# A change to a kernel

A Trainium2 kernel in raw Bass for eight cores. Each change is traced through the code before it is run; then its result is given, and at the end why.

## The inputs

The reference program's inputs, by name, type and shape, before any split over the cores:

~~~text
x: float32 [8, 256, 128]
ctx_512: float32 [8, 1601, 64]
L0_xattn_Wq: float32 [128, 128]
L0_xattn_bq: float32 [128]
L0_xattn_Wk: float32 [64, 128]
L0_xattn_bk: float32 [128]
L0_xattn_Wv: float32 [64, 128]
L0_xattn_bv: float32 [128]
L0_xattn_Wo: float32 [128, 128]
L0_xattn_bo: float32 [128]
L0_ffn_gamma1: float32 [128]
L0_ffn_Wq: float32 [128, 128]
L0_ffn_bq: float32 [128]
L0_ffn_Wdown: float32 [128, 64]
L0_ffn_bdown: float32 [64]
L0_ffn_Wup: float32 [64, 256]
L0_ffn_bup: float32 [256]
L0_ffn_Wo: float32 [128, 128]
L0_ffn_bo: float32 [128]
L0_ffn_gamma2: float32 [128]
L0_ffn_Wg: float32 [128, 8]
L0_ffn_bg: float32 [8]
L0_ffn_We: float32 [8, 128, 128]
L1_xattn_Wq: float32 [128, 1024]
L1_xattn_Wk: float32 [64, 1024]
L1_xattn_Wv: float32 [64, 1024]
L1_xattn_Wo: float32 [1024, 128]
L1_xattn_bo: float32 [128]
L1_ffn_w1: float32 [512, 128]
L1_ffn_conv_w: float32 [512, 1, 3]
L1_ffn_conv_b: float32 [512]
L1_ffn_w2: float32 [128, 512]
L2_xattn_Wq: float32 [128, 128]
L2_xattn_bq: float32 [128]
L2_xattn_Wk: float32 [64, 128]
L2_xattn_bk: float32 [128]
L2_xattn_Wv: float32 [64, 128]
L2_xattn_bv: float32 [128]
L2_ffn_macro_w: float32 [128, 4]
L2_ffn_micro_w: float32 [4, 128, 2]
L2_ffn_gate_w: float32 [8, 128, 256]
L2_ffn_up_w: float32 [8, 128, 256]
L2_ffn_down_w: float32 [8, 256, 128]
L3_xattn_Wq: float32 [128, 128]
L3_xattn_Wkv: float32 [256, 64]
L3_xattn_Wo: float32 [128, 128]
L3_ffn_gate_w: float32 [32, 128]
L3_ffn_gate_bias: float32 [32]
L3_ffn_w_gate: float32 [32, 64, 128]
L3_ffn_w_up: float32 [32, 64, 128]
L3_ffn_w_down: float32 [32, 128, 64]
L3_ffn_sh_gate: float32 [128, 128]
L3_ffn_sh_up: float32 [128, 128]
L3_ffn_sh_down: float32 [128, 128]
~~~

## The kernel

This version passes the check below. Parts that the changes do not touch are left out, as marked.

~~~python
import math
from contextlib import ExitStack
import concourse.bass as bass
from concourse import mybir
F32 = mybir.dt.float32
F16 = mybir.dt.float16
BF16 = mybir.dt.bfloat16
ALU = mybir.AluOpType
ACT = mybir.ActivationFunctionType
AX = mybir.AxisListType
P = 128
CORES = 8
B, S, D, DC, LK = 1, 256, 128, 64, 1601
NT = B * S // P
QT = S // P
# ... lines 16 to 39 left out
        first = last = None
        for k, handle in enumerate(sorted(taken, key=lambda h: h.num)):
            first = handle.num if k == 0 or handle.num != last + 1 else first
            last = handle.num
            runs[first] = last
        for first, last in runs.items():
            nc.gpsimd.sem_clear(range(first, last + 1))
        nc.all_engine_barrier()
    def sem(n):
        handle = stack.enter_context(nc.semaphore(f"{name}_{n}"))
        taken.append(handle)
        return handle
    runs = {}
    stack.callback(clear)
    return sem
class Weights:
    def __init__(self, nc, stack, name, sources, views, room):
        self.tile, self.loads, self.each, start = {}, [], {}, 0
        self.nc, self.stack, self.name, self.sources = nc, stack, name, sources
        self.arrived = stack.enter_context(nc.semaphore(f"{name}_weights"))
        for n, src in sources.items():
            shape, parts = views.get(n, (src.shape, [tuple(slice(None) for _ in src.shape)]))
            words = math.prod(shape[1:])
            tile = room[0:shape[0], start:start + words]
            self.tile[n] = tile if len(shape) == 2 else tile.rearrange("p (a b) -> p a b", a=shape[1])
            self.loads += [(self.tile[n][part], src) for part in parts]
            start += words
        self.all = 16 * len(self.loads)
    def tiles(self, *names):
        return [self.tile[n] for n in names]
    def load_each(self, sp, *names):
        for n in names:
            self.each[n] = self.stack.enter_context(self.nc.semaphore(f"{self.name}_{n}_here"))
            sp.dma_start(self.tile[n], self.sources[n]).then_inc(self.each[n], 16)
    def load_part(self, sp, n, key, part):
        self.each[key] = self.stack.enter_context(self.nc.semaphore(f"{self.name}_{key}_here"))
        sp.dma_start(self.tile[n][:, part, :], self.sources[n][:, part, :]).then_inc(self.each[key], 16)
    def load(self, sp):
        for dst, src in self.loads:
# ... lines 79 to 87 stand in the diff
        self.nc, self.g, self.stats, self.xn = nc, g, sb("stats", [P, NT, 6]), sb("xn", [P, NT, D])
        self.stats_done, self.moments_done, self.std_done = sem("stats_done"), sem("moments_done"), sem("std_done")
        self.rstd_done, self.xn_done, self.turned, self.xnT_done = sem("rstd_done"), sem("xn_done"), sem("xn_turned"), sem("xnT_done")
    def by_vector(self, dve):
        nc, g, stats = self.nc, self.g, self.stats
        for t in range(NT):
            nc.vector.bn_stats(stats[:, t, :], g.x[:, t, :]).then_inc(self.stats_done, 1)
        for t in range(NT):
            dve.wait_ge(self.stats_done, t + 1)
            nc.vector.bn_aggr(g.mv[:, t, :], stats[:, t, :]).then_inc(self.moments_done, 1)
        dve.wait_ge(self.std_done, 1)
        nc.vector.reciprocal(g.rstd[:, :], g.std[:, :]).then_inc(self.rstd_done, 1)
        dve.wait_ge(self.rstd_done, 1)
        for t in range(NT):
            nc.vector.tensor_scalar(self.xn[:, t, :], g.x[:, t, :], g.mv[:, t, 0:1], g.rstd[:, t:t + 1], ALU.subtract, ALU.mult).then_inc(self.xn_done, 1)
    def root(self, act):
        nc, g = self.nc, self.g
        act.wait_ge(self.moments_done, NT)
        nc.scalar.activation(g.std[:, :], g.mv[:, :, 1], ACT.Sqrt, bias=g.cols[:, 0:1]).then_inc(self.std_done, 1)
    def turn(self, pe, bank):
        for t in range(NT):
            pe.wait_ge(self.xn_done, t + 1)
            self.nc.tensor.transpose(bank[:, t * P:(t + 1) * P], self.xn[:, t, :], self.g.ident[:, :]).then_inc(self.turned, 1)
    def turned_out(self, act, bank):
        act.wait_ge(self.turned, NT)
        self.nc.scalar.activation(self.g.xnT[:, 0, :], bank[:, 0:S], ACT.Copy).then_inc(self.xnT_done, 1)
class ExpertSplit:
    PARTS, RAW, MOST = 4, 3, 5
    def __init__(self, nc, g, stack, sem, name, w):
        self.nc = nc
        self.raw = [stack.enter_context(nc.sbuf_tensor(f"{name}_raw_w{k}", [P, self.MOST, P], F32)) for k in range(self.RAW)]
        self.jobs = []
        for parts, n in zip([*g.experts["w16"], [g.experts["sel"]]], ("wg", "wu", "wd", "sel")):
            rows_, chunks = w[n].shape[0], w[n].shape[1]
            for k in range(self.PARTS):
                self.jobs.append((w[n], rows_, slice(k * chunks // self.PARTS, (k + 1) * chunks // self.PARTS), parts))
# ... lines 124 to 149 left out
        before = [k for k in range(job) if len(self.jobs[k][3]) == 2]
# ... lines 151 to 158 left out
def small_attention(nc, g, name, w, ahead, scale, experts, first=None):
    H, DH, HG, W = 16, 8, 4, 32
    G, HV, MROW = H // HG, DH + 1, 0
    N = HG * P
    SB, MB, PB = 2, 3, 4
# ... lines 164 to 167 left out
    WIDTHS = [(0, 512), (512, 512), (1024, 512), (1536, LK - 1536)]
    TAIL = len(WIDTHS) - 1
    with ExitStack() as c:
        sem = semaphores(nc, c, name)
        sb = lambda n, s, d=F32: c.enter_context(nc.sbuf_tensor(f"{name}_{n}", s, d))
        pb = lambda n, s: c.enter_context(nc.psum_tensor(f"{name}_{n}", s, F32))
# ... lines 174 to 187 left out
        warm = sb("warm", [P, 1])
        split = ExpertSplit(nc, g, c, sem, name, experts)
        stage = sb("stage", [DC, LK]) if first else None
        ps_s, ps_m = [pb(f"ps_s{i}", [P, 2 * N]) for i in range(SB)], [pb(f"ps_m{i}", [P, 512]) for i in range(MB)]
        ps_o = pb("ps_o", [P, P])
# ... lines 193 to 213 left out
        timed += [(head - 3, dict(kind="Q1", g=0)), (head - 2.9, dict(kind="QD", g=0))]
# ... lines 215 to 225 left out
        for u in range(G * QT):
# ... lines 227 to 229 left out
            q2 = dict(kind="Q2", **f)
# ... lines 231 to 233 left out
            for i, (j, k) in enumerate(pieces):
                timed.append((window + i * KT / len(pieces), dict(kind="M", j=j, piece=k, first=i == 0, **f)))
# ... lines 236 to 246 left out
        incs = {"S": dict(qk=1, ex=1), "PV": dict(pv=1), "M": dict(mm=1, mr=1), "MF": dict(nm=1), "K": {}, "K0": {}, "KD": {}, "KW": {}, "WS": {}, "V": {}, "QA": {},
                "Q1": dict(mj=1, mf=1), "QD": {}, "Q2": dict(mj=1, mf=1),
                "A": dict(ac=1), "TA": {}, "T": dict(mj=1, mf=1, rc=1), "W": dict(mj=1, mf=1), "O": dict(mj=1, mf=1), "B": {}, "E": {}}
        plan = Plan(timed, incs, dict(qk=0, ex=0, pv=PB, mm=0, mr=0, nm=0, mj=0, mf=1, ac=0, rc=0))
        sides = {(op["kind"], op["u"]): op for op in plan.steps if op["kind"] == "Q2"}
        turns = [op for op in plan.steps if op["kind"] in ("S", "K", "V", "QA")]
        for i, op in enumerate(turns):
            op["slot"], op["prior"] = ps_s[i % SB], turns[i - SB] if i >= SB else None
# ... lines 255 to 266 left out
        lent = [op for op in plan.steps if op["kind"] in ("M", "Q1", "Q2", "T", "W", "O")]
        for i, op in enumerate(lent):
            op["bank"], op["before"] = ps_m[i % MB], lent[i - MB] if i >= MB else None
        turn_bank = ps_m[MB - 1]
        def bank_free(engine, op):
            before = op["before"]
            if before and before["kind"] == "M":
# ... lines 274 to 298 left out
        def _(pe):
# ... lines 300 to 317 left out
            def keep_busy(times, bank=ps_m[1]):
                for k in range(times):
                    nc.tensor.matmul(bank[:, 0:P], g.ones[:, :], g.ones[:, :], start=True, stop=True)
# ... lines 321 to 326 left out
            def turn_back(op, bank, groups):
                taken = g.ident[:, :].rearrange("p (h r) -> p h r", r=W)[:, :, 0:HV]
                for gg in groups:
                    r = nc.tensor.matmul(bank[:, gg * HG * HV:(gg + 1) * HG * HV].rearrange("p (h d) -> p h d", d=HV),
                                         acc[:, gg, op["q"] * P:(op["q"] + 1) * P], taken, start=True, stop=True)
                return r
            def emit(op):
# ... lines 334 to 344 left out
                elif k == "PV":
# ... lines 346 to 353 left out
                    for i, t in enumerate(CHUNKS[op["chunk"]]):
                        n = rows(t)
                        for j in range(HG):
                            h0 = (op["g"] * HG + j) * HV
                            r = nc.tensor.matmul(ps_o[W * j:W * j + HV, 0:P], v[0:n, t, h0:h0 + HV],
                                                 prob[0:n, m % PB, i * N + j * P:i * N + (j + 1) * P], start=t == 0, stop=t == KT - 1)
                    r.then_inc(pv, 1)
                elif k == "M":
# ... lines 362 to 372 left out
                    bank, (k0, n) = op["bank"], WIDTHS[op["piece"]]
                    if op["u"] == 0 and op["piece"] == 0:
                        keep_busy(1, bank)
                    for i in range(HG if op["piece"] == TAIL else 1):
                        r = nc.tensor.matmul(bank[:, i * n:(i + 1) * n], q16[:, op["g"], op["j"] + i, op["q"] * P:(op["q"] + 1) * P],
# ... lines 378 to 400 left out
                elif k == "TA":
                    bank_free(pe, op["last"])
                    pe.wait_ge(ac, (G - 1) * QT)
                    turn_back(op, op["last"]["bank"], range(G - 1))
                elif k in ("Q1", "Q2", "T", "W", "O"):
                    bank_free(pe, op)
                    pe.wait_ge(mf, at(op, "mf", 1))
                    if k == "Q1":
# ... lines 409 to 411 left out
                        r = nc.tensor.matmul(op["bank"][:, 0:S], wq[:, op["g"], :], g.xnT[:, 0, :], start=True, stop=True)
                    elif k == "Q2":
                        pe.wait_ge(nm, at(op, "nm"))
                        for j in range(HG):
                            r = nc.tensor.matmul(op["bank"][MROW:MROW + 1, j * P:(j + 1) * P], negm[:, op["par"], j:j + 1], g.ident16[:, :], start=True, stop=True)
                    elif k == "T":
                        pe.wait_ge(ac, op["u"] + 1)
                        r = turn_back(op, op["bank"], range(G) if op["u"] < G * QT - 1 else [G - 1])
                    elif k == "W":
                        r = nc.tensor.transpose(op["bank"][:, 0:P], on[:, op["q"], :], g.ident[:, :])
                    elif k == "O":
                        weights_here(pe, "wo")
                        r = nc.tensor.matmul(op["bank"][:, 0:D], onT[:, op["q"] * P:(op["q"] + 1) * P], wo[:, :], start=True, stop=True)
# ... lines 425 to 427 left out
        def _(act):
            if first:
# ... lines 430 to 432 left out
                nc.scalar.activation(warm[:, :], g.ones[:, 0:1], ACT.Sqrt)
# ... lines 434 to 469 left out
            def emit(op):
                k = op["kind"]
                if k == "S":
# ... lines 473 to 476 left out
                    nc.scalar.activation(prob[0:n, m % PB, 0:width], op["slot"][0:n, 0:width], ACT.Exp).then_inc(ex, 1)
# ... lines 478 to 492 left out
                elif k == "Q1":
                    act.wait_ge(mj, at(op, "mj"))
                    nc.scalar.activation(qneg[:, :], op["bank"][:, 0:S], ACT.Identity, bias=bqn[:, 0:1], scale=g.cols[:, 9:10]).then_inc(qx, 1)
                    nc.scalar.activation(qf[:, 0, :], op["bank"][:, 0:S], ACT.Identity, bias=bqs[:, 0:1], scale=g.cols[:, 1:2]).then_inc(mf, 1)
                elif k == "QA":
                    nc.scalar.activation(warm[:, :], g.cols[:, 0:1], ACT.Exp)
# ... lines 499 to 502 left out
                elif k == "Q2":
                    act.wait_ge(mj, at(op, "mj"))
                    nc.scalar.activation(q16[MROW:MROW + 1, op["g"], :, op["q"] * P:(op["q"] + 1) * P],
                                         op["bank"][MROW:MROW + 1, 0:N].rearrange("p (j q) -> p j q", j=HG), ACT.Copy).then_inc(mf, 1)
                elif k == "E":
                    split.round(act, op["job"])
                elif k == "A":
                    act.wait_ge(pv, at(op, "pv"))
                    nc.scalar.activation(acc[:, op["g"], op["q"] * P:(op["q"] + 1) * P], ps_o[:, 0:P], ACT.Copy).then_inc(ac, 1)
                    if op["u"] == G * QT - 1:
                        root_ready(nc, g)
                elif k == "W":
                    act.wait_ge(mj, at(op, "mj"))
                    nc.scalar.activation(onT[:, op["q"] * P:(op["q"] + 1) * P], op["bank"][:, 0:P], ACT.Copy).then_inc(mf, 1)
            plan.run(emit)
        @block.vector
        def _(dve):
            dve.sem_inc(mf, 1)
            nc.vector.memset(ps_o[:, :], 0.0).then_inc(out_zeroed, 1)
            if first:
                nc.vector.memset(g.ones[:, :], 1.0).then_inc(ones_made, 1)
# ... lines 524 to 556 left out
            def emit(op):
                k = op["kind"]
                if k == "M":
# ... lines 560 to 562 left out
                    bank, n = op["bank"], WIDTHS[op["piece"]][1]
                    if op["piece"] == TAIL:
                        nc.vector.reduce_max(mx[:, op["par"], :, TAIL], bank[:, 0:HG * n].rearrange("p (j n) -> p j n", n=n), AX.X).then_inc(mr, 1)
                    else:
                        nc.vector.reduce_max(mx[:, op["par"], op["j"], op["piece"]:op["piece"] + 1], bank[:, 0:n], AX.X).then_inc(mr, 1)
# ... lines 568 to 573 left out
                elif k == "MF":
                    dve.wait_ge(mr, at(op, "mr"))
                    if op["u"] >= 2:
                        dve.wait_ge(mj, at(sides["Q2", op["u"] - 2], "mj"))
# ... lines 578 to 582 left out
                elif k == "T":
                    dve.wait_ge(mj, at(op, "mj"))
                    heads = op["bank"][:, 0:H * HV].rearrange("p (h r) -> p h r", r=HV)
# ... lines 586 to 589 left out
                elif k == "O":
# ... lines 591 to 593 left out
                    nc.vector.tensor_tensor(g.x[:, op["q"], :], op["bank"][:, 0:D], g.x[:, op["q"], :], ALU.add).then_inc(mf, 1)
# ... lines 595 to 640 left out
                elif k == "E":
                    split.rest(pool, op["job"])
            plan.run(emit)
def wide_attention(nc, g, name, w, ahead, H, HG, DH, scale, combined, biased):
    G = H // HG
    C1 = DC + 1
    N = HG * S
    PAIR = 2 // HG
    PB, SB, MB = 8, 3, 3
    POOLED = 9
    SV = KT - POOLED + 1
    total = B * G
    with ExitStack() as c:
        sem = semaphores(nc, c, name)
        sb = lambda n, s, d=F32: c.enter_context(nc.sbuf_tensor(f"{name}_{n}", s, d))
        pb = lambda n, s: c.enter_context(nc.psum_tensor(f"{name}_{n}", s, F32))
        wq, wk, wv, bo = w.tiles("wq", "wk", "wv", "bo")
        wo = w.tile["wo"] if combined else None
        bq = w.tile["bq"] if biased else None
        wqk = sb("wqk", [P, H, P])
        bqk = sb("bqk", [1, P]) if biased else None
        wvo = sb("wvo", [P, G, D])
        k_a, k_b, v = g.ctx_a, g.ctx_b, g.ctx_v
        q_a, q_b = sb("q_a", [P, 4, N], F16), sb("q_b", [C1, 4, N], F16)
        mx, negm = sb("mx", [P, QT, HG, NP_]), sb("negm", [P, QT, HG], F16)
        prob = sb("prob", [P, PB, N])
        sum_p, sum_v = sb("sum_p", [P, 2, N]), sb("sum_v", [P, 2, N])
        acc = sb("acc", [P, S])
        warm = sb("warm", [P, 1])
        norm = LayerNorm(nc, g, c, sem, name)
        xbo, rec2 = sb("xbo", [P, S]), sb("rec2", [P, QT])
        ps_s, ps_m = [pb(f"ps_s{i}", [P, 512]) for i in range(SB)], [pb(f"ps_m{i}", [P, 512]) for i in range(MB)]
        ps_o, ps_w = pb("ps_o", [P, 512]), pb("ps_w", [P, 512])
        qk, ex, pv, mm, mr, nm = sem("scores"), sem("exped"), sem("pv"), sem("maxmm"), sem("maxed"), sem("negmax")
        mj, mf, qc = sem("side"), sem("side_free"), sem("q_cast")
# ... lines 676 to 682 stand in the diff
            window = base - KT - LEAD
            f = dict(s=s, g=s % G, par=s % 2, par4=s % 4)
            q1, q2 = dict(kind="Q1", **f), dict(kind="Q2", **f)
            timed += [(window - 4.5, dict(kind="F", **f)), (window - 4, q1), (window - 3, dict(kind="Q1D", **f)), (base - LEAD - 0.1, dict(kind="MF", **f)), (base - LEAD + 0.2, q2)]
            pieces = [(j, q, k) for j in range(HG) for k in range(NP_) for q in range(QT)]
            for i, (j, q, k) in enumerate(pieces):
                timed.append((window + i * KT / len(pieces), dict(kind="M", j=j, q=q, piece=k, first=i == 0, queries=q1, **f)))
            for t in range(KT):
                timed.append((base + t - 3, dict(kind="S", t=t, queries=q2, **f)))
                behind = t + 1 if PAIR == 2 and t % 2 == 0 and t < KT - 1 else t
                timed.append((base + behind + 0.4 + 0.01 * (t % 2), dict(kind="PV", t=t, **f)))
            timed += [(base + KT - 0.4, dict(kind="A", **f)), (base + KT + 1.9, dict(kind="C", **f)),
                      (base + KT + 7.6, dict(kind="N", **f)), (base + KT + 8.9, dict(kind="ND", **f))]
        timed += [(KT * total + 11, dict(kind="O", **f)), (KT * total + 12, dict(kind="OD", **f))]
        assert total == 1 and G == 1
        incs = {"S": dict(qk=1, ex=1), "PV": dict(pv=1), "M": dict(mm=1, mr=1), "MF": dict(nm=1),
# ... lines 699 to 705 stand in the diff
        def _(sp):
            ahead.load(sp)
        @block.tensor
        def _(pe):
            pe.sem_inc(pv, PB)
# ... lines 711 to 718 stand in the diff
                        pe.wait_ge(mf, at(op["queries"], "mf"))
                    pe.wait_ge(ex, at(op, "ex", SB))
                    bank = ps_s[(op["count"]["qk"] - 1) % SB]
                    nc.tensor.matmul(bank[0:n, 0:N], k_a[:, t * P:t * P + n], q_a[:, op["par4"], :], start=True, stop=False)
                    nc.tensor.matmul(bank[0:n, 0:N], k_b[0:C1, t * P:t * P + n], q_b[:, op["par4"], :],
                                     start=False, stop=True).then_inc(qk, 1)
                elif k == "PV":
                    t, n = op["t"], rows(op["t"])
                    m = op["count"]["pv"] - PB - 1
                    if t == 0 and op["count"]["ac"] > 0:
                        pe.wait_ge(ac, at(op, "ac"))
                    pe.wait_ge(ex, at(op, "pv", PB - SB))
                    for j in range(HG):
                        r0 = DC * (t % 2 if PAIR == 2 else j)
                        r = nc.tensor.matmul(ps_o[r0:r0 + DC, 0:S], v[0:n, t, :],
                                             prob[0:n, m % PB, j * S:(j + 1) * S], start=t < PAIR, stop=t >= KT - PAIR)
                    r.then_inc(pv, 1)
                elif k == "M":
                    if op["first"]:
                        pe.wait_ge(mf, at(op["queries"], "mf"))
                    pe.wait_ge(mr, at(op, "mr", MB))
                    k0, n = PIECES[op["piece"]]
                    q0 = op["j"] * S + op["q"] * P
                    r0 = DC * (op["q"] % 2)
                    nc.tensor.matmul(ps_m[(op["count"]["mm"] - 1) % MB][:, 0:n], q_a[r0:r0 + DC, op["par4"], q0:q0 + P],
                                     g.ctx_hi[r0:r0 + DC, k0:k0 + n], start=True, stop=True).then_inc(mm, 1)
                elif k in ("F", "Q1", "Q2", "N", "O"):
                    pe.wait_ge(mf, at(op, "mf", 1))
                    if k == "F":
                        for j in range(HG):
                            h = op["g"] * HG + j
                            r = nc.tensor.matmul(ps_w[:, j * DC:(j + 1) * DC], wq[:, h, :], wk[:, h, :], start=True, stop=True)
                            if combined:
                                r = nc.tensor.matmul(ps_w[0:DC, 2 * DC + j * D:2 * DC + (j + 1) * D], wv[:, h, :], wo[:, h, :], start=True, stop=True)
                        if biased:
                            r = nc.tensor.matmul(ps_w[0:1, 2 * DC:3 * DC], bq[:, :], wk[:, 0, :], start=True, stop=True)
                    elif k == "Q1":
                        pe.wait_ge(norm.xnT_done, 1)
                        for j in range(HG):
                            if biased:
                                nc.tensor.matmul(ps_w[:, j * S:(j + 1) * S], bqk[:, :], g.ones2[0:1, :], start=True, stop=False)
                            r = nc.tensor.matmul(ps_w[:, j * S:(j + 1) * S], wqk[:, op["g"] * HG + j, :], g.xnT[:, 0, :],
                                                 start=not biased, stop=True)
                    elif k == "Q2":
                        pe.wait_ge(nm, at(op, "nm"))
                        for j in range(HG):
                            for q in range(QT):
                                c0 = j * S + q * P
                                r = nc.tensor.matmul(ps_w[DC:C1, c0:c0 + P], negm[:, q, j:j + 1], g.ident16[:, :], start=True, stop=True)
                    elif k == "N":
                        pe.wait_ge(sv, op["s"] * SV + 2 * SV)
                        for q in range(QT):
                            r = nc.tensor.matmul(ps_w[:, q:q + 1], sum_v[:, op["par"], q * P:(q + 1) * P], g.ones[:, 0:1], start=True, stop=True)
                    elif k == "O":
                        pe.wait_ge(ac, at(op, "ac"))
                        for q in range(QT):
# ... lines 775 to 781 stand in the diff
            plan.run(emit)
        @block.scalar
# ... lines 784 to 790 stand in the diff
            def emit(op):
                k = op["kind"]
                if k == "S":
                    t, n = op["t"], rows(op["t"])
                    act.wait_ge(qk, at(op, "qk"))
                    act.wait_ge(pv, at(op, "qk"))
                    st = op["s"]
                    if t >= PB:
                        act.wait_ge(sp_, st * POOLED + (POOLED + t - PB + 1))
                    elif t + KT - PB < POOLED:
                        act.wait_ge(sp_, st * POOLED + (t + KT - PB + 1))
                    else:
                        act.wait_ge(sv, st * SV + (t + KT - PB - POOLED + 1))
                    m = op["count"]["qk"] - 1
                    nc.scalar.activation(prob[0:n, m % PB, :], ps_s[m % SB][0:n, 0:N], ACT.Exp).then_inc(ex, 1)
                elif k == "F":
                    act.wait_ge(mj, at(op, "mj"))
                    if combined:
                        for j in range(HG):
                            nc.scalar.activation(wvo[j * DC:j * DC + DC, op["g"], :], ps_w[0:DC, 2 * DC + j * D:2 * DC + (j + 1) * D], ACT.Copy)
                    if biased:
                        nc.scalar.activation(bqk[:, :].rearrange("p (k c) -> p k c", k=2), ps_w[0:1, None, 2 * DC:3 * DC].broadcast_to([1, 2, DC]),
                                             ACT.Copy, scale=scale)
                    heads = slice(op["g"] * HG, (op["g"] + 1) * HG)
                    nc.scalar.activation(wqk[:, heads, :].rearrange("p h (k c) -> p h k c", k=2),
                                         ps_w[:, 0:HG * DC].rearrange("p (h c) -> p h c", h=HG)[:, :, None, :].broadcast_to([P, HG, 2, DC]),
                                         ACT.Copy, scale=scale).then_inc(mf, 1)
                    norm.turned_out(act, ps_o)
# ... lines 819 to 824 stand in the diff
                elif k == "A":
                    act.wait_ge(pv, at(op, "pv"))
                    nc.scalar.activation(acc[:, :], ps_o[:, 0:S], ACT.Copy).then_inc(ac, 1)
            plan.run(emit)
            root_ready(nc, g)
        @block.vector
        def _(dve):
            dve.sem_inc(mr, MB)
# ... lines 833 to 840 stand in the diff
                    t, n = op["t"], rows(op["t"])
                    m = op["count"]["pv"] - PB - 1
                    dve.wait_ge(ex, at(op, "pv", PB - SB))
                    dst = sum_v[0:n, op["par"], :]
                    if t == POOLED + 1:
                        nc.vector.tensor_tensor(dst, prob[:, (m - 1) % PB, :], prob[:, m % PB, :], ALU.add).then_inc(sv, 2)
                    else:
                        dve.wait_ge(sv, op["s"] * SV + (t - POOLED + SV))
                        nc.vector.tensor_tensor(dst, dst, prob[0:n, m % PB, :], ALU.add).then_inc(sv, 1)
                elif k == "C":
                    dve.wait_ge(sp_, op["s"] * POOLED + 2 * POOLED)
                    dve.wait_ge(sv, op["s"] * SV + 2 * SV - 1)
                    dst = sum_v[:, op["par"], :]
                    nc.vector.tensor_tensor(dst, dst, sum_p[:, op["par"], :], ALU.add).then_inc(sv, 1)
                elif k == "M":
                    if op["first"] and op["count"]["nm"] > 0:
                        dve.wait_ge(nm, at(op, "nm"))
                    dve.wait_ge(mm, at(op, "mm"))
                    n = PIECES[op["piece"]][1]
                    nc.vector.reduce_max(mx[:, op["q"], op["j"], op["piece"]:op["piece"] + 1],
                                         ps_m[(op["count"]["mm"] - 1) % MB][:, 0:n], AX.X).then_inc(mr, 1)
                elif k == "MF":
                    dve.wait_ge(mr, at(op, "mr"))
                    nc.vector.tensor_reduce(negm[:, :, :], mx[:, :, :, :], AX.X, ALU.max, negate=True).then_inc(nm, 1)
                elif k == "Q1D":
# ... lines 866 to 871 stand in the diff
                elif k == "OD":
                    dve.wait_ge(mj, at(op, "mj"))
                    dve.wait_ge(mf, at(op, "mf", 1))
                    for q in range(QT):
                        r = nc.vector.scalar_tensor_tensor(g.x[:, q, :], ps_out[q][:, 0:D], rec2[:, q:q + 1], xbo[:, q * D:(q + 1) * D],
                                                           ALU.mult, ALU.add)
                    r.then_inc(mf, 1)
            plan.run(emit)
        @block.gpsimd
        def _(pool):
            pool.sem_inc(sp_, POOLED)
            def emit(op):
                if op["kind"] == "PV" and 0 < op["t"] < POOLED:
                    m = op["count"]["pv"] - PB - 1
                    pool.wait_ge(ex, at(op, "pv", PB - SB))
                    dst = sum_p[:, op["par"], :]
                    if op["t"] == 1:
                        if op["s"] >= 2:
                            pool.wait_ge(sv, op["s"] * SV)
                        nc.gpsimd.tensor_tensor(dst, prob[:, (m - 1) % PB, :], prob[:, m % PB, :], ALU.add).then_inc(sp_, 2)
                    else:
                        pool.wait_ge(sp_, op["s"] * POOLED + (op["t"] + POOLED))
                        nc.gpsimd.tensor_tensor(dst, dst, prob[:, m % PB, :], ALU.add).then_inc(sp_, 1)
            plan.run(emit)
def folded_attention(nc, g, name, w, ahead, scale):
    H, HG = 16, 2
    G = H // HG
    C1 = DC + 1
    N = HG * S
    SB, MB, PB = 2, 2, 6
    CHUNKS = [list(range(2 * c, min(2 * c + 2, KT))) for c in range(-(-KT // 2))]
    NCH = len(CHUNKS)
    SUMS = NCH
    with ExitStack() as c:
        sem = semaphores(nc, c, name)
        sb = lambda n, s, d=F32: c.enter_context(nc.sbuf_tensor(f"{name}_{n}", s, d))
        pb = lambda n, s: c.enter_context(nc.psum_tensor(f"{name}_{n}", s, F32))
# ... lines 909 to 916 left out
        warm = sb("warm", [P, 1])
        ps_s, ps_m = [pb(f"ps_s{i}", [P, 2 * N]) for i in range(SB)], [pb(f"ps_m{i}", [P, 512]) for i in range(MB)]
        ps_o, ps_w = pb("ps_o", [P, 512]), pb("ps_w", [P, 512])
# ... lines 920 to 926 left out
        for s in range(G):
# ... lines 928 to 930 left out
            q1, q2 = dict(kind="Q1", **f), dict(kind="Q2", **f)
            timed += [(window - 3, q1), (window - 2.9, dict(kind="Q1D", **f)), (base - LEAD - 0.1, dict(kind="MF", **f)), (base - LEAD + 0.2, q2)]
            pieces = [(j, q, k) for j in range(HG) for k in range(NP_) for q in range(QT)]
            for i, (j, q, k) in enumerate(pieces):
                timed.append((window + i * KT / len(pieces), dict(kind="M", j=j, q=q, piece=k, first=i == 0, queries=q1, **f)))
# ... lines 936 to 940 left out
        incs = {"H": {}, "S": dict(qk=1, ex=1), "PV": dict(pv=1), "M": dict(mm=1, mr=1), "MF": dict(nm=1),
                "Q1": dict(mj=1, mf=1, qc=1), "Q1D": {}, "Q2": dict(mj=1, mf=1), "A": dict(ac=1),
                "N": dict(mj=1, mf=1), "O": dict(mj=1, mf=1, xs=QT * HG)}
        plan = Plan(timed, incs, dict(qk=0, ex=SB, pv=PB, mm=0, mr=MB, nm=0, mj=0, mf=1, qc=0, ac=0, xs=0))
# ... lines 945 to 953 left out
        def _(pe):
            pe.sem_inc(pv, PB)
            def keep_busy():
                nc.tensor.matmul(ps_s[1][:, 0:512], g.ctx_a[:, 0:P], g.ctx_a[:, 0:512], start=True, stop=True)
            for k in range(4):
                keep_busy()
            for t in range(NT):
                pe.wait_ge(xn_done, t + 1)
                nc.tensor.transpose(ps_o[:, t * P:(t + 1) * P], xn[:, t, :], g.ident[:, :]).then_inc(turned, 1)
            def emit(op):
                k = op["kind"]
                if k == "S":
# ... lines 966 to 968 left out
                    slot = ps_s[(op["count"]["qk"] - 1) % SB]
                    for i, t in enumerate(CHUNKS[op["chunk"]]):
                        n, bank = rows(t), slice(i * N, (i + 1) * N)
                        nc.tensor.matmul(slot[0:n, bank], g.ctx_a[:, t * P:t * P + n], q_a[:, op["par4"], :], start=True, stop=False)
                        r = nc.tensor.matmul(slot[0:n, bank], g.ctx_b[0:C1, t * P:t * P + n], q_b[:, op["par4"], :], start=False, stop=True)
                    r.then_inc(qk, 1)
                elif k == "PV":
# ... lines 976 to 979 left out
                    for i, t in enumerate(CHUNKS[op["chunk"]]):
                        n = rows(t)
                        for j in range(HG):
                            r = nc.tensor.matmul(ps_o[DC * j:DC * j + DC, 0:S], g.ctx_v[0:n, t, :],
                                                 prob[0:n, m % PB, i * N + j * S:i * N + (j + 1) * S], start=t == 0, stop=t == KT - 1)
                    r.then_inc(pv, 1)
                elif k == "M":
                    if op["first"]:
                        pe.wait_ge(qc, at(op["queries"], "qc"))
                    pe.wait_ge(mr, at(op, "mr", MB))
                    k0, n = PIECES[op["piece"]]
                    q0 = op["j"] * S + op["q"] * P
                    nc.tensor.matmul(ps_m[(op["count"]["mm"] - 1) % MB][:, 0:n], q_a[:, op["par4"], q0:q0 + P],
# ... lines 993 to 995 left out
                elif k in ("Q1", "Q2", "N", "O"):
                    pe.wait_ge(mf, at(op, "mf", 1))
                    if k == "Q1":
# ... lines 999 to 1003 left out
                    elif k == "Q2":
# ... lines 1005 to 1009 left out
                    elif k == "N":
# ... lines 1011 to 1014 left out
                        for q in range(QT):
                            for j in range(HG):
                                c0 = j * S + q * P
                                r = nc.tensor.matmul(ps_w[:, q * HG + j:q * HG + j + 1], total[:, op["par"], c0:c0 + P], g.ones[:, 0:1], start=True, stop=True)
# ... lines 1019 to 1026 left out
        def _(act):
# ... lines 1028 to 1030 left out
            nc.scalar.activation(warm[:, :], g.ones[:, 0:1], ACT.Exp)
            act.wait_ge(turned, NT)
            nc.scalar.activation(g.xnT[:, 0, :], ps_o[:, 0:S], ACT.Copy).then_inc(xnT_done, 1)
            def emit(op):
                k = op["kind"]
                if k == "S":
# ... lines 1037 to 1045 left out
                    nc.scalar.activation(prob[0:n, m % PB, 0:width], ps_s[m % SB][0:n, 0:width], ACT.Exp).then_inc(ex, 1)
                elif k == "Q1":
                    act.wait_ge(mj, at(op, "mj"))
                    nc.scalar.activation(q_a[:, op["par4"], :], ps_w[:, 0:N], ACT.Copy).then_inc(qc, 1)
                elif k == "Q2":
                    act.wait_ge(mj, at(op, "mj"))
                    nc.scalar.activation(q_b[DC:C1, op["par4"], :], ps_w[DC:C1, 0:N], ACT.Copy).then_inc(mf, 1)
                elif k == "A":
# ... lines 1054 to 1056 left out
                    nc.scalar.activation(acc[:, op["par"], :], ps_o[:, 0:S], ACT.Copy).then_inc(ac, 1)
# ... lines 1058 to 1064 left out
        def _(dve):
            dve.sem_inc(mr, MB)
# ... lines 1067 to 1080 left out
            def emit(op):
                k = op["kind"]
                if k == "M":
# ... lines 1084 to 1087 left out
                    nc.vector.reduce_max(mx[:, op["q"], op["j"], op["piece"]:op["piece"] + 1],
                                         ps_m[(op["count"]["mm"] - 1) % MB][:, 0:n], AX.X).then_inc(mr, 1)
# ... lines 1090 to 1151 left out
def head_mix_ffn(nc, g, name, w, ahead, next_scale):
# ... lines 1153 to 1155 left out
    with ExitStack() as c:
        sem = semaphores(nc, c, name)
        sb = lambda n, s, d=F32: c.enter_context(nc.sbuf_tensor(f"{name}_{n}", s, d))
        pb = lambda n, s, d=F32: c.enter_context(nc.psum_tensor(f"{name}_{n}", s, d))
# ... lines 1160 to 1173 left out
        ps_t, ps_q, ps_u, ps_y = ([pb(f"ps_{n}{k}", [P, 512]) for k in range(2)] for n in "tquy")
        att = lambda t: ps_u[t][:, D:3 * D]
        o_raw = lambda t: ps_u[t][:, D:2 * D]
# ... lines 1177 to 1206 left out
        def _(pe):
            pe.wait_ge(w.arrived, w.all)
            nc.tensor.matmul(ps_q[0][:, 0:2 * D], wdT[:, :], wup[:, :], start=True, stop=True).then_inc(folded, 1)
            nc.tensor.matmul(ps_q[1][:, 0:C3], g.ones[0:1, :], brow[:, :], start=True, stop=False)
# ... lines 1211 to 1232 left out
            def outputs(t):
                pe.wait_ge(o_done, t + 1)
                nc.tensor.transpose(ps_u[t][:, 0:P], o[:, t, :], g.ident[:, :]).then_inc(o_turned, 1)
                nc.tensor.matmul(ps_y[t][:, 0:D], g.ones[0:1, :], bo[:, :], start=True, stop=False)
# ... lines 1237 to 1239 left out
                nc.tensor.transpose(ps_u[t][:, 0:P], z2[:, t, :], g.ident[:, :]).then_inc(z2_turned, 1)
# ... lines 1241 to 1253 left out
        def _(act):
# ... lines 1255 to 1262 left out
            def exponents(t):
                act.wait_ge(centred, t + 1)
                nc.scalar.activation(eatt[:, t, :], att(t), ACT.Exp, scale=DH ** -0.5).then_inc(exp_done, 1)
                nc.scalar.activation(e_here(t), att(t)[:, POOLED[t] * H:], ACT.Exp, scale=DH ** -0.5).then_inc(exp_done, 1)
# ... lines 1267 to 1280 left out
            def turned_out(t):
                act.wait_ge(o_turned, t + 1)
                nc.scalar.activation(oT[:, t, :], ps_u[t][:, 0:P], ACT.Copy).then_inc(oT_done, 1)
# ... lines 1284 to 1297 left out
            nc.scalar.activation(z2T[:, 0, :], ps_u[0][:, 0:P], ACT.Copy, scale=gamma2[:, 0:1]).then_inc(z2T_done, 1)
# ... lines 1299 to 1301 left out
            for t in range(NT):
                act.wait_ge(ntop_done, t + 1)
                nc.scalar.activation(eg[:, t, :], lraw[:, t, :], ACT.Exp, bias=ntop[:, t:t + 1], accum_out=gsum[:, t:t + 1]).then_inc(eg_done, 1)
# ... lines 1305 to 1322 left out
        def _(dve):
# ... lines 1324 to 1397 left out
            nc.vector.tensor_scalar(z2T[:, 1, :], ps_u[1][:, 0:P], gamma2[:, 0:1], None, ALU.mult).then_inc(z2T_done, 1)
# ... lines 1399 to 1420 left out
def conv_ffn(nc, g, name, w, ahead):
    F = 512
    FC = F // P
    HF = FC // 2
    with ExitStack() as c:
        sem = semaphores(nc, c, name)
        sb = lambda n, s, d=F32: c.enter_context(nc.sbuf_tensor(f"{name}_{n}", s, d))
        pb = lambda n, s, d=F32: c.enter_context(nc.psum_tensor(f"{name}_{n}", s, d))
        wt = w.tiles("w1", "w2")
        convw, convb = w.tiles("convw", "convb")
        stats, sized = sb("stats", [P, NT, 6]), sb("sized", [P, F])
        wa = [sb(f"wa{k}", [P, F]) for k in range(2)]
        wb = [sb(f"wb{k}", [P, F], BF16) for k in range(2)]
        wsum, wmean, wscale = sb("wsum", [P, 2]), sb("wmean", [P, 2]), sb("wscale", [P, 2])
        z, za, zi = sb("z", [P, QT, D]), sb("za", [P, QT, D]), sb("zi", [P, QT, D], BF16)
        amax, inv, scl, diag = sb("amax", [P, QT]), sb("inv", [P, QT]), sb("scl", [P, QT]), sb("diag", [P, QT, P])
        xiT, invb = sb("xiT", [P, S], BF16), sb("invb", [P, S])
        hd, y0, y1 = sb("hd", [P, FC, S + 2]), sb("y0", [P, FC, S]), sb("y1", [P, FC, S])
        y2, hs = sb("y2", [P, FC, S]), sb("hs", [P, FC, S])
        part, amax2, inv2, scl2, back2 = (sb("part", [P, 2, QT]), sb("amax2", [P, QT]), sb("inv2", [P, QT]), sb("scl2", [P, QT]),
                                          sb("back2", [P, QT]))
        ha, hi, hiT = sb("ha", [P, QT, 2, HF * P]), sb("hi", [P, QT, F], BF16), sb("hiT", [P, QT, FC, P], BF16)
        identb = sb("identb", [P, P], BF16)
        ps_b, ps_h, ps_u, ps_y = pb("ps_b", [P, 512]), pb("ps_h", [P, 1024]), pb("ps_u", [P, 1024]), pb("ps_y", [P, 512])
        ps_v = [pb(f"ps_v{q}", [P, 1024], BF16) for q in range(QT)]
        ps_t, ps_d = ps_v[0], (ps_y, ps_b)
        stats_done, moments_done, std_done, rstd_done = sem("stats_done"), sem("moments_done"), sem("std_done"), sem("rstd_done")
        sized_up, mean_mm, means_done, tern = sem("sized_up"), sem("mean_mm"), sem("means_done"), [sem(f"ternary{k}") for k in range(2)]
        identb_done, quant_step, diag_done, zi_done = sem("identb_done"), sem("quant_step"), sem("diag_done"), sem("zi_done")
        turned, xiT_done, invb_done, up, deq_done = sem("turned"), sem("xiT_done"), sem("invb_done"), sem("up"), sem("deq_done")
        convw_done = sem("convw_done")
        middle, first_tap, last_tap, shaped, back = sem("middle"), sem("first_tap"), sem("last_tap"), sem("shaped"), sem("back")
        parts, quant2_step, hi_done, turned2, hiT_done = sem("parts"), sem("quant2_step"), sem("hi_done"), sem("turned2"), sem("hiT_done")
        down, added = sem("down"), sem("added")
        block = c.enter_context(nc.Block())
        @block.sync
        def _(sp):
# ... lines 1458 to 1467 stand in the diff
                r = nc.tensor.transpose(ps_t[:, q * P:(q + 1) * P], zi[:, q, :], identb[:, :])
            r.then_inc(turned, 1)
            pe.wait_ge(diag_done, QT)
            for q in range(QT):
                r = nc.tensor.matmul(ps_b[:, q * P:(q + 1) * P], g.ones[:, :], diag[:, q, :], start=True, stop=True)
            r.then_inc(turned, 1)
            pe.wait_ge(xiT_done, 1)
            pe.wait_ge(tern[0], 3)
            for f in range(FC):
                nc.tensor.matmul(ps_h[:, f * S:(f + 1) * S], wb[0][:, f * P:(f + 1) * P], xiT[:, :], start=True, stop=True).then_inc(up, 1)
            fill_pause(nc, g, ps_u, 16)
            for f in range(FC):
                pe.wait_ge(shaped, f + 1)
                for q in range(QT):
                    c0 = f // HF * 512 + q * HF * P + f % HF * P
                    r = nc.tensor.transpose(ps_u[:, c0:c0 + P], hs[:, f, q * P:(q + 1) * P], g.ident[:, :])
                r.then_inc(back, 1)
            pe.wait_ge(invb_done, 1)
            fill_pause(nc, g, ps_b, 12)
            for q in range(QT):
                pe.wait_ge(hi_done, q + 1)
                for f in range(FC):
                    r = nc.tensor.transpose(ps_v[q][:, f * P:(f + 1) * P], hi[:, q, f * P:(f + 1) * P], identb[:, :])
                r.then_inc(turned2, 1)
            pe.wait_ge(tern[1], 3)
            for q in range(QT):
                pe.wait_ge(hiT_done, q + 1)
                for f in range(FC):
                    r = nc.tensor.matmul(ps_d[q][:, 0:D], hiT[:, q, f, :], wb[1][:, f * D:(f + 1) * D], start=f == 0, stop=f == FC - 1)
                r.then_inc(down, 1)
        @block.scalar
        def _(act):
            def magnitudes(k):
                act.wait_ge(w.arrived, w.all)
                if k == 1:
# ... lines 1503 to 1523 left out
            nc.scalar.activation(hiT[:, 0, :, :].rearrange("p f s -> p (f s)"), ps_v[0][:, 0:F], ACT.Copy).then_inc(hiT_done, 1)
            act.wait_ge(turned2, 2)
            nc.scalar.activation(hiT[:, 1, :, :].rearrange("p f s -> p (f s)"), ps_v[1][:, 0:F], ACT.Copy).then_inc(hiT_done, 1)
            root_ready(nc, g)
        @block.vector
        def _(dve):
# ... lines 1530 to 1570 left out
            nc.vector.tensor_scalar(wmean[:, :], ps_y[:, 0:2], 1.0 / (F * D), 1e-5, ALU.mult, ALU.max).then_inc(means_done, 1)
# ... lines 1572 to 1593 left out
            for k in range(2):
                dve.wait_ge(back, HF * (k + 1))
                nc.vector.tensor_reduce(part[:, k, :], ps_u[:, k * 512:(k + 1) * 512].rearrange("p (q f) -> p q f", q=QT), AX.X, ALU.max,
# ... lines 1597 to 1600 left out
            src = ps_u[:, :].rearrange("p (k q f) -> p q k f", k=2, q=QT)
# ... lines 1602 to 1614 left out
def expert_ffn(nc, g, name, w, ahead, NF, FE, shared, routing, beside):
# ... lines 1616 to 1623 left out
    with ExitStack() as c:
        sem = semaphores(nc, c, name)
        sb = lambda n, s, d=F32: c.enter_context(nc.sbuf_tensor(f"{name}_{n}", s, d))
        pb = lambda n, s, d=F32: c.enter_context(nc.psum_tensor(f"{name}_{n}", s, d))
# ... lines 1628 to 1636 left out
        warm = sb("warm", [P, 1])
        norm = LayerNorm(nc, g, c, sem, name)
        ps_g, ps_u, ps_c = ([pb(f"ps_{n}{k}", [P, 512]) for k in range(2)] for n in "guc")
        ps_o, ps_l, ps_k = pb("ps_o", [P, 512]), pb("ps_l", [P, 512]), ps_c[1]
# ... lines 1641 to 1651 left out
        def _(pe):
            pe.sem_inc(down, HB)
            def products(bank, weights, cc, parts, first, last):
                for k, (a, b) in enumerate(((0, 0), (1, 0), (0, 1))):
                    r = nc.tensor.matmul(bank, weights[a][:, cc, :], parts[b], start=first and k == 0, stop=last and k == 2)
                return r
            def gate_up(n):
# ... lines 1659 to 1661 left out
                products(ps_u[n % 2][:, 0:S], w16[1], n, z, True, True).then_inc(ins, 1)
            norm.turn(pe, ps_o)
# ... lines 1664 to 1678 left out
            for slot in range(NC + LAG):
# ... lines 1680 to 1687 left out
                if 0 <= m < NC:
                    pe.wait_ge(split, m + 3)
                    products(ps_o[:, 0:S], w16[2], m, [h1[:, m % HB, :], h2[:, m % HB, :]], m == 0, m == NC - 1).then_inc(down, 1)
            pe.wait_ge(o_out, 1)
            for q in range(QT):
                r = nc.tensor.transpose(ps_o[:, q * P:(q + 1) * P], oT[:, q * P:(q + 1) * P], g.ident[:, :])
            r.then_inc(o_turned, 1)
        @block.scalar
        def _(act):
# ... lines 1697 to 1701 left out
            nc.scalar.activation(warm[:, :], g.ones[:, 0:1], ACT.Sigmoid)
            norm.turned_out(act, ps_o)
# ... lines 1704 to 1724 left out
            nc.scalar.activation(oT[:, :], ps_o[:, 0:S], ACT.Copy, scale=1 / WS).then_inc(o_out, 1)
# ... lines 1726 to 1735 left out
        def _(dve):
# ... lines 1737 to 1740 left out
            def gated():
# ... lines 1742 to 1744 left out
                nc.vector.tensor_tensor(su[:, n, :], sg[:, n % 2, :], ps_u[n % 2][:, 0:S], ALU.mult).then_inc(su_done, 1)
# ... lines 1746 to 1767 left out
            xb = g.xb[:, 0, :]
            nc.vector.tensor_tensor(xb, ps_o[:, 0:S], xb, ALU.add).then_inc(added, 1)
# ... lines 1770 to 1848 left out
def network(nc, a, out):
    with ExitStack() as c:
# ... lines 1851 to 1853 left out
        g.xb = g.x[:, :, :].rearrange("p (b q) d -> p b (q d)", q=QT)
# ... lines 1855 to 1857 left out
        g.ident, g.ones = sb("ident", [P, P]), sb("ones", [P, P])
# ... lines 1859 to 1901 left out
def laid_out(inputs):
# ... lines 1903 to 1981 left out
    a["f3.before"] = np.broadcast_to(np.tril(np.ones((8, 8), np.float32), -1), (P, 8, 8))
# ... lines 1983 to 1991 left out
        for core in range(CORES):
# ... lines 1993 to 2002 left out
~~~

## The check

Each version is built for the chip and then run in the instruction-level simulator with its race detector on. The run must end, and the outputs must be finite and agree with the reference within bounds. A version can fail by a data race, a semaphore race, a deadlock, NaN or inf, wrong values, a read of memory that it has not written, or a refusal by the build. The simulator fills memory that was never written with NaN and refuses most reads of bytes that still belong to an earlier tile.

## Change 1, to the kernel above

~~~diff
--- before.py
+++ after.py
@@ -79,9 +79,9 @@
             sp.dma_start(dst, src).then_inc(self.arrived, 16)
 def root_ready(nc, g):
     nc.scalar.activation(g.root[:, :], g.cols[:, 0:1], ACT.Sqrt)
-def fill_pause(nc, g, bank, n):
+def fill_pause(nc, g, bank, n, columns=P):
     for _ in range(n):
-        nc.tensor.matmul(bank[:, 0:P], g.ones[:, :], g.ones[:, :], start=True, stop=True)
+        nc.tensor.matmul(bank[:, 0:columns], g.ones[:, :], g.ones[:, 0:columns], start=True, stop=True)
 class LayerNorm:
     def __init__(self, nc, g, stack, sem, name):
         sb = lambda n, s: stack.enter_context(nc.sbuf_tensor(f"{name}_{n}", s, F32))
@@ -676,7 +676,6 @@
         ac = sem("acc_out")
         sp_, sv = sem("sum_pool"), sem("sum_vector")
         LEAD = 8
-        PAUSE = {"F": 4, "Q1": 4, "Q2": 3}
         timed = []
         for s in range(total):
             base = KT * s
@@ -699,7 +698,7 @@
                 "Q1": dict(mj=1, mf=1, qc=1), "Q1D": {}, "Q2": dict(mj=1, mf=1), "A": dict(ac=1),
                 "N": dict(mj=1, mf=1), "ND": {}, "C": {}, "O": dict(mj=1, mf=1), "OD": {}, "F": dict(mj=1, mf=1)}
         plan = Plan(timed, incs, dict(qk=0, ex=SB, pv=PB, mm=0, mr=MB, nm=0, mj=0, mf=1, qc=0, ac=0))
-        bo_mm, bo_added, ps_x = sem("bias_made"), sem("bias_added"), ps_m[MB - 1]
+        bo_mm, bo_added, ps_x = sem("bias_made"), sem("bias_added"), ps_o
         ps_out = ps_s[0:QT]
         block = c.enter_context(nc.Block())
         @block.sync
@@ -711,8 +710,10 @@
             pe.wait_ge(w.arrived, w.all)
             def emit(op):
                 k = op["kind"]
-                if k in PAUSE or k == "M":
-                    fill_pause(nc, g, ps_s[0], PAUSE.get(k, 4 if op.get("first") else 1))
+                if k == "M":
+                    fill_pause(nc, g, ps_s[0], 4 if op["first"] else 1, P // 2)
+                elif k == "Q2":
+                    fill_pause(nc, g, ps_s[0], 3)
                 if k == "S":
                     t, n = op["t"], rows(op["t"])
                     if t == 0:
@@ -775,7 +776,9 @@
                             r = nc.tensor.matmul(ps_out[q][:, 0:D], acc[:, q * P:(q + 1) * P], wvo[:, 0, :], start=True, stop=True)
                     r.then_inc(mj, 1)
                     if k == "F":
+                        fill_pause(nc, g, ps_s[0], 2)
                         norm.turn(pe, ps_o)
+                    elif k == "Q1":
                         for q in range(QT):
                             r = nc.tensor.matmul(ps_x[:, q * D:(q + 1) * D], g.ones[0:1, :], bo[:, :], start=True, stop=True)
                         r.then_inc(bo_mm, 1)
@@ -784,7 +787,6 @@
         def _(act):
             act.sem_inc(ex, SB)
             norm.root(act)
-            nc.scalar.activation(warm[:, :], g.ones[:, 0:1], ACT.Exp)
             if not combined:
                 act.wait_ge(w.arrived, w.all)
                 nc.scalar.activation(wvo[:, 0, :], wv[:, 0, :], ACT.Copy)
@@ -819,6 +821,7 @@
                 elif k == "Q1":
                     act.wait_ge(mj, at(op, "mj"))
                     nc.scalar.activation(q_a[:, op["par4"], :], ps_w[:, 0:N], ACT.Copy).then_inc(qc, 1)
+                    nc.scalar.activation(warm[:, :], g.ones[:, 0:1], ACT.Exp)
                 elif k == "Q2":
                     act.wait_ge(mj, at(op, "mj"))
                     nc.scalar.activation(q_b[DC:C1, op["par4"], :], ps_w[DC:C1, 0:N], ACT.Copy).then_inc(mf, 1)
@@ -833,8 +836,6 @@
             dve.sem_inc(mf, 1)
             dve.sem_inc(sv, SV)
             norm.by_vector(dve)
-            dve.wait_ge(bo_mm, 1)
-            nc.vector.tensor_tensor(xbo[:, :], ps_x[:, 0:S], g.xb[:, 0, :], ALU.add).then_inc(bo_added, 1)
             def emit(op):
                 k = op["kind"]
                 if k == "PV" and op["t"] > POOLED:
@@ -866,6 +867,8 @@
                     dve.wait_ge(qc, at(op, "qc"))
                     nc.vector.scalar_tensor_tensor(q_b[0:DC, op["par4"], :], q_a[0:DC, op["par4"], :], g.cols[0:DC, 5:6],
                                                    ps_w[0:DC, 0:N], ALU.mult, ALU.add).then_inc(mf, 1)
+                    dve.wait_ge(bo_mm, 1)
+                    nc.vector.tensor_tensor(xbo[:, :], ps_x[:, 0:S], g.xb[:, 0, :], ALU.add).then_inc(bo_added, 1)
                 elif k == "ND":
                     dve.wait_ge(mj, at(op, "mj"))
                     nc.vector.reciprocal(rec2[:, :], ps_w[:, 0:QT]).then_inc(mf, 1)
@@ -1458,10 +1461,10 @@
             ahead.load(sp)
         @block.tensor
         def _(pe):
-            fill_pause(nc, g, ps_u, 8)
+            fill_pause(nc, g, ps_u, 3)
             pe.wait_ge(sized_up, 2)
             nc.tensor.matmul(ps_y[:, 0:2], g.ones[:, :], wsum[:, :], start=True, stop=True).then_inc(mean_mm, 1)
-            fill_pause(nc, g, ps_u, 10)
+            fill_pause(nc, g, ps_u, 2)
             pe.wait_ge(identb_done, 1)
             pe.wait_ge(zi_done, 1)
             for q in range(QT):
~~~

### Trace

**Step 1. The hunks.**
- `fill_pause` gets `columns=P`, applied to `bank[:, 0:columns]` and `g.ones[:, 0:columns]`.
- `PAUSE` is deleted from `wide_attention`.
- `ps_x` moves from `ps_m[2]` to `ps_o`.
- In the PE `emit`, fills run before M (4 or 1, at 64 columns) and Q2 (3), all into `ps_s[0]`. F and Q1 lose theirs.
- After F's products come 2 fills, then `norm.turn`. The bias matmuls and `bo_mm` move from F to Q1.
- ACT: the `warm` Exp moves from the start to Q1, after the `q_a` copy.
- DVE: the `bo_mm` wait and the `xbo` add move from before `plan.run` to the end of Q1D.
- `conv_ffn`: fills into `ps_u` go from 8 to 3 and from 10 to 2.

**Step 2. Is the narrowed fill legal, and does the default preserve other callers?** With `columns = 64` the stationary operand is `g.ones[:, :]`, [128,128], the moving operand is [128,64] and the output is [128,64] fp32, 256 bytes per partition inside one 2 KiB bank. The shapes agree. A four-argument caller, as in `conv_ffn`, gets `columns=128`, the former text. `op["first"]` is read only under `k == "M"`, and each M is built with `first=i == 0`, so no key is missing. No other printed line of `wide_attention` uses `PAUSE`.

**Step 3. Can a fill in `ps_s[0]` destroy a score or meet a reader?** `total == 1` is asserted, so s = 0 and base = 0. Q2 sits at 0 - 8 + 0.2 = -7.8; the first S, t = 0, sits at -3. M pieces run from `window` = -KT - 8 and end before -8. F is at window - 4.5. Every fill is thus ahead of the first score matmul on the PE queue, and the Trainium skill says matmuls start and complete in program order. ACT reads `ps_s[m % SB]` only after `act.wait_ge(qk, ...)`, whose increment comes from an S matmul. `ps_out = ps_s[0:QT]` is written at O, far later. The S matmul opens with `start=True`, so fill data are overwritten. No collision here.

**Step 4. `ps_x = ps_o`: is the bias write ordered after the transposed data are read?** `norm.turn(pe, ps_o)` writes columns 0:128 and 128:256, incrementing `turned` to NT = 2. ACT, at the end of F, runs `norm.turned_out(act, ps_o)`: it waits `turned` ≥ 2, reads `bank[:, 0:S]`, and increments `xnT_done`. The bias matmuls write the same columns 0:256, so a placement still in F would have been a fault. They now stand under `elif k == "Q1":`, and Q1 earlier executes `pe.wait_ge(norm.xnT_done, 1)`. That increment is attached to the reading activation, so the read is complete when the PE passes. The write comes later on the same queue; it is ordered.

**Step 5. Does the bias pair damage itself through `has_written`?** q = 0 writes 0:128 with `start=True`; q = 1 writes 128:256 with `start=True`. The second clears bits over the bank but leaves data, and neither accumulates. `bo_mm` is on the q = 1 matmul, which finishes last. Operands: `g.ones[0:1, :]` and `bo[:, :]` are unchanged, and `pe.wait_ge(w.arrived, w.all)` precedes `emit`.

**Step 6. Could the Q1 accounting have moved with the bias?** `r.then_inc(mj, 1)` comes before the `if k == "F"` block and still names the last product of F or Q1. The bias rebinds `r` afterwards and increments only `bo_mm`. In F the two fills return nothing, so `mj` is untouched. ACT's Q1 wait on `mj` covers `ps_w`; the bias goes to `ps_o`, another bank, so the simultaneous ACT read of `ps_w` and PE write of `ps_o` do not collide.

**Step 7. Does DVE's moved wait make a cycle?** The order to run by hand is:
- ACT `norm.root` waits `moments_done`, which DVE gives from loads of `g.x` without waiting on PE. DVE then waits `std_done`, given by root, and makes `xn`.
- PE F waits `mf` ≥ 1, given by `dve.sem_inc(mf, 1)`, writes its products, then turns after `xn_done`.
- ACT F copies, increments `mf` to 2, and makes `xnT`.
- PE Q1 waits `mf` ≥ 2 and `xnT_done`, multiplies, then issues the bias with no further wait.
- ACT Q1 gives `qc`; DVE Q1D waits `qc`, issues the add giving `mf` = 3, then waits `bo_mm` ≥ 1, already in PE's path.

PE's next wait, M's `mf` ≥ 3, is fed before DVE reaches the new wait. No cycle exists, and the removed early wait held up only DVE.

**Step 8. Is the first PV write into `ps_o` ordered after the `xbo` read?** This is the sharpest question, because Q1D's `mf` increment precedes the read: the scalar_tensor_tensor raises `mf`, then `xbo` reads `ps_x[:, 0:S]`. A PE that relied on `mf` = 3 alone could overwrite `ps_o` early. PE does not write `ps_o` at M; M writes `ps_m`. After `xbo` DVE runs the M `reduce_max` operations, then MF, whose `tensor_reduce` carries `nm`. Q2 on PE executes `pe.wait_ge(nm, at(op, "nm"))`, here 1. The Trainium skill calls the VectorE queue strict FIFO and has the next DVE op wait for the pipe to empty; besides, MF itself waits `mr` for all pieces, and those reductions stand behind `xbo`. So `nm` = 1 implies the PSUM read is over. PV, at 1.4 and later, stands behind Q2 on PE. The order holds, and the same chain keeps DVE and PE off that bank together. The ACT read of `ps_o` at A waits `pv`.

**Step 9. PV accumulation on the bank.** With HG = 2 both halves start at t = 0 (`t < 1`) at partitions 0 and 64; with HG = 1, t = 0 takes partitions 0:64 and t = 1 takes 64:128, both with `start=True`. Each half is two quadrants, so stale bias data and bits are cleared before any addition.

**Step 10. `xbo` to its consumer.** OD reads `xbo` on DVE after `mj` of O. O waits `ac`, which follows PV, which follows `nm` as in step 8, so the write is finished. `bo_added` is waited on by no printed line, which removes no ordering. `g.xb` aliases `g.x`; the only later printed write of it in this function is OD's, after that same chain. The add takes one PSUM input and one SBUF input, which is legal.

**Step 11. Moved `warm` Exp.** It reads `g.ones[:, 0:1]`, already a PE operand earlier in the function, and writes `warm`, which nothing reads. It carries no increment, and `qc` is on the copy ahead of it. Between the old and new places ACT runs Sqrt and Copy; S still uses Exp by name, so values are unaffected.

**Step 12. `conv_ffn` fills.** Does a reader need the dropped writes? `ps_u` is read after `back`. The transposes fill c0 = f//2·512 + q·256 + f%2·128: f = 0 gives 0 and 256, f = 1 gives 128 and 384, f = 3 gives 640 and 896. All 1024 columns are covered, so the fills supply no data, and none increments a semaphore.

**Step 13. Weighing.** Nothing found reaches a failure. The riskiest new access is DVE's read of `ps_o` issued after its own `mf` increment; `pe.wait_ge(nm, at(op, "nm"))` at Q2 closes it ahead of PV. The second is the bias write over the transposed block, closed by `pe.wait_ge(norm.xnT_done, 1)`. The forecast is that the version passes.

Verdict before the run: it passes the check (chance of passing: 93 in 100).

### Result

The version passed the check.

## Why change 1 passed

A near version failed with a data race:

~~~text
PsumBankConflict: PSUM bank conflict (core 0): PE WRITE(a2_ps_m2) and the earlier DVE READ(a2_ps_m2) both use PSUM bank 5, partitions 0-31, and nothing orders them: the earlier instruction is DVE instruction #463 and engine PE is only synchronized with DVE instructions through #462.
Prior Instruction I-4654 : DVE TensorTensor wait:S[a2_bias_made]>=1 out=[dt.float32@a2_xbo_set:[[256, 128], [1, 256]]] in=[dt.float32@a2_ps_m2_set:[[512, 128], [1, 256]], dt.float32@x_sb_set:[[256, 128], [1, 256]]] op=AluOpType.add  update:S[a2_bias_added]++1
[cut]
~~~

From that version to this one:

~~~diff
--- before.py
+++ after.py
@@ -699,5 +699,5 @@
                 "N": dict(mj=1, mf=1), "ND": {}, "C": {}, "O": dict(mj=1, mf=1), "OD": {}, "F": dict(mj=1, mf=1)}
         plan = Plan(timed, incs, dict(qk=0, ex=SB, pv=PB, mm=0, mr=MB, nm=0, mj=0, mf=1, qc=0, ac=0))
-        bo_mm, bo_added, ps_x = sem("bias_made"), sem("bias_added"), ps_m[MB - 1]
+        bo_mm, bo_added, ps_x = sem("bias_made"), sem("bias_added"), ps_o
         ps_out = ps_s[0:QT]
         block = c.enter_context(nc.Block())
~~~

The weak point is the moved `xbo` add. In Q1D it stands after the instruction that raises `mf`, so PE may pass `pe.wait_ge(mf, at(op["queries"], "mf"))` at the first M while the add is still reading `ps_x`.

The near version kept `ps_x` as `ps_m[MB - 1]`, that is `ps_m[2]`. M banks rotate by `MB` = 3, so the third M writes `ps_m[2]`. The initial `dve.sem_inc(mr, MB)` lets the first three M pass without any reduction. The message fits: the add is DVE #463, and PE is synchronized only through #462, likely the `mf` increment just before it.

With `ps_x = ps_o`, no M touches the bank. PE next writes it at PV, behind Q2's `pe.wait_ge(nm, at(op, "nm"))`. `nm` comes from MF, which follows the add and all the reductions on DVE's in-order queue. On the other side, `pe.wait_ge(norm.xnT_done, 1)` in Q1 puts the bias matmuls after ACT's read of the transposed block.

The kernel before the change also used `ps_m[2]`, but its add stood before `plan.run`, hence before Q1D's `mf` increment, so M's `mf` wait covered it.

The rule is from the PSUM skill page and the message: two engines' accesses to one bank and quadrant must be ordered.

On a chip. No chip run of this version is shown, and a pass in the simulator leaves that open.

The trace in hindsight. Step 8 decided it: it saw that `mf` precedes the read, that M writes `ps_m`, and that `nm` guards PV. The near run confirms that `mf` alone is too early.

False in step 11: "Between the old and new places ACT runs Sqrt and Copy". `norm.root(act)` precedes the removed Exp, so only Copy runs between.

Too broad in step 8: "has the next DVE op wait for the pipe to empty". The VectorE page adds that a next op which is not held starts earlier. The FIFO order and the `mr` and `nm` waits carry the conclusion.

Loose in step 9: "stale bias data and bits are cleared". By the PSUM page a start clears only the bits; the old data are overwritten by the starting matmuls, which cover the same columns 0:256.

The pass settles, for the simulator, the moved wait of step 7 and the `ps_o` reuse. Definitions of `Plan` and `at` are left out; their counts rested on inference.

To carry over. When a PSUM read is moved behind the increment that used to cover it, find the next access to that bank and quadrant by another engine and check that it is ordered after the read, for example by a wait on the read itself or on a compute instruction after it. Initial credits on a rotation semaphore, like `mr` here, cover no such read.
